# A change to a kernel

A Trainium2 kernel in raw Bass. Each change is traced through the code before it is run; then its result is given, and at the end why.

## The inputs

The reference program's inputs, by name, type and shape:

~~~text
L0_attn_hidden_states: float32 [2, 1024, 256]
L0_attn_Wqkv_w: float32 [4096, 256]
L0_attn_Wqkv_b: float32 [4096]
L0_attn_lambda_q1: float32 [128]
L0_attn_lambda_k1: float32 [128]
L0_attn_lambda_q2: float32 [128]
L0_attn_lambda_k2: float32 [128]
L0_attn_subln_w: float32 [256]
L0_attn_out_w: float32 [256, 2048]
L0_attn_out_b: float32 [256]
L0_ffn_W1: float32 [1024, 256]
L0_ffn_W2: float32 [256, 1024]
L0_ffn_W3: float32 [1024, 256]
L1_attn_Wq: float32 [256, 256]
L1_attn_bq: float32 [256]
L1_attn_Wk: float32 [256, 256]
L1_attn_bk: float32 [256]
L1_attn_Wv: float32 [256, 256]
L1_attn_bv: float32 [256]
L1_attn_Wo: float32 [256, 256]
L1_attn_bo: float32 [256]
L1_ffn_w12: float32 [8, 256, 256]
L1_ffn_w3: float32 [8, 256, 128]
L1_ffn_router_w: float32 [8, 256]
L1_ffn_expert_bias: float32 [8]
L1_ffn_sw1: float32 [1024, 256]
L1_ffn_sw2: float32 [1024, 256]
L1_ffn_sw3: float32 [256, 1024]
~~~

## The kernel

This version passes the check below. Parts that the changes do not touch are left out, as marked.

~~~python
from contextlib import ExitStack
import numpy as np
import concourse.bass as bass
from concourse import mybir
F32 = mybir.dt.float32
F32R = mybir.dt.float32r
BF16 = mybir.dt.bfloat16
ACT = mybir.ActivationFunctionType
ALU = mybir.AluOpType
AX = mybir.AxisListType
P = 128
B, T, HID = 2, 1024, 256
NT = T // P
KC = HID // P
HALF = 512
# ... lines 16 to 19 left out
E0 = 2 * D0
# ... lines 21 to 23 left out
UNITS0 = 12
# ... lines 25 to 30 left out
MAX_ROW = 32
SCALE1 = float(D1 ** -0.5)
CH_F0, CH_SHARED, CH_ROUTED = 8, 8, 8
EXPERTS = 8
CHUNKS = CH_F0 + CH_SHARED + CH_ROUTED
# ... lines 36 to 40 left out
def program(nc, d, ctx):
    def sem(name):
        return ctx.enter_context(nc.semaphore(name))
    def sb(name, shape, dt=F32, scope=ctx):
        return scope.enter_context(nc.sbuf_tensor(name, shape, dt))
    ps = [ctx.enter_context(nc.psum_tensor(f"ps{i}", [P, 2 * HALF], F32)) for i in range(4)]
    ring = [ps[0][:, 0:HALF], ps[0][:, HALF:], ps[1][:, 0:HALF], ps[1][:, HALF:]]
    xt_bank = [ps[2][:, 0:HALF], ps[2][:, HALF:], ps[3][:, 0:HALF], ps[3][:, HALF:]]
    X = sb("X", [P, NT, HID])
    XT_h = sb("XT_h", [P, KC, T], F32R)
    XT_l = sb("XT_l", [P, KC, T], F32R)
    ident = sb("ident", [P, P])
    ident_bf = sb("ident_bf", [P, P], BF16)
    mask_bf = sb("mask_bf", [P, P], BF16)
    rows_bc = sb("rows_bc", [P, 3, HID])
    subln = sb("subln", [P, KC])
    eps_col = sb("eps_col", [P, 1])
    bsel = sb("bsel", [P, 2])
    isum = sb("isum", [P, 32])
    rbias = sb("rbias", [P, EXPERTS])
    first = sb("first", [P, EXPERTS])
# ... lines 62 to 68 left out
    mv = sb("mv", [P, NT, 2])
    sd = sb("sd", [P, NT])
    rstd = sb("rstd", [P, NT])
    with ExitStack() as s:
        mask_raw = sb("mask_raw", [P, P], F32, s)
        lam_in = sb("lam_in", [P, 4, D0], F32, s)
        lam_prod = sb("lam_prod", [P, 2, D0], F32, s)
        lam_sum = sb("lam_sum", [P, 2], F32, s)
        lam_exp = sb("lam_exp", [P, 2], F32, s)
        hada_raw = sb("hada_raw", [P, P], F32, s)
        hada = sb("hada", [P, P], F32R, s)
        w2a = sb("w2a", [P, CH_F0, HID], F32, s)
        w2b = sb("w2b", [P, CH_F0, HID], F32, s)
        w2_h = sb("w2_h", [P, CH_F0, HID], F32R, s)
        w2_l = sb("w2_l", [P, CH_F0, HID], F32R, s)
    with ExitStack() as s:
        O = sb("O", [P, NT, HEADS0, E0], F32, s)
# ... lines 86 to 97 stand in the diff
            PT_l = sb("PT_l", [P, T], F32R, s2)
            sq_junk = ps[3][:, HALF:HALF + E0]
            nmax = sb("nmax", [P, 4, 2], F32, s2)
            lsum = sb("lsum", [P, 4, 2], F32, s2)
            rsum = sb("rsum", [P, 8, 2], F32, s2)
            mixc = sb("mixc", [P, 4], F32, s2)
        with ExitStack() as s2:
            Wo_raw = sb("Wo_raw", [P, 2 * HEADS0, HID], F32, s2)
            Wo_h = sb("Wo_h", [P, 2 * HEADS0, HID], F32R, s2)
            Wo_l = sb("Wo_l", [P, 2 * HEADS0, HID], F32R, s2)
            On = sb("On", [P, HEADS0, E0], F32, s2)
            OT_h = [sb(f"OT_h{i}", [P, 2 * HEADS0, P], F32R, s2) for i in range(2)]
            OT_l = [sb(f"OT_l{i}", [P, 2 * HEADS0, P], F32R, s2) for i in range(2)]
# ... lines 111 to 120 left out
    with ExitStack() as s:
# ... lines 122 to 133 left out
        tb = sb("tb", [P, NT, EXPERTS], F32, s)
        comb_oh = sb("comb_oh", [P, 2, NT, EXPERTS], F32, s)
# ... lines 136 to 141 stand in the diff
        V1 = sb("V1", [P, NT, HID], F32, s)
        Vs = sb("Vs", [P, NT, 4, 32], F32, s)
# ... lines 144 to 153 left out
        rsum1 = sb("rsum1", [P, NT], F32, s)
        OTs = sb("OTs", [P, T], F32, s)
# ... lines 156 to 161 stand in the diff
    wo_in = sem("wo_in")
    w2_out = sem("w2_out")
# ... lines 164 to 169 left out
    pre_dve = sem("pre_dve")
    pre_act = sem("pre_act")
    pre_pe = sem("pre_pe")
    pre_hi = sem("pre_hi")
    w2_ready = sem("w2_ready")
    z_done = sem("z_done")
    ln_st = sem("ln_st")
    ln_ag = sem("ln_ag")
    ln_sd = sem("ln_sd")
    ln_rs = sem("ln_rs")
    ln_done = sem("ln_done")
    xt_ps = sem("xt_ps")
    xt_hi = sem("xt_hi")
    xt_lo = sem("xt_lo")
    xb_done = sem("xb_done")
# ... lines 185 to 189 left out
    pj_dve = sem("pj_dve")
# ... lines 191 to 211 left out
    ot_ps = sem("ot_ps")
    ot_hi = sem("ot_hi")
# ... lines 214 to 219 stand in the diff
    up_mm = sem("up_mm")
    silu_done = sem("silu_done")
    gu_used = sem("gu_used")
# ... lines 223 to 225 left out
    down_mm = sem("down_mm")
# ... lines 227 to 232 left out
    rt_dve = sem("rt_dve")
    ct_ps = sem("ct_ps")
# ... lines 235 to 269 left out
    y1_mm = sem("y1_mm")
# ... lines 271 to 274 left out
    def tile(i, n=P):
        return slice(i * n, (i + 1) * n)
# ... lines 277 to 310 left out
        half = 0 if k < 4 else HALF
        return kb, max(half, kb * P), half + HALF
# ... lines 313 to 326 stand in the diff
            sp.dma_start(bva[:], d["bva"][g].partition_broadcast(P)).then_inc(wa_in, 16)
        def load_wb(g):
# ... lines 329 to 332 left out
        def load_chunk(b, c, j, down):
            cc = b * CHUNKS + c
# ... lines 335 to 347 stand in the diff
                sp.wait_ge(pj_dve, it * UNITS_IT + UNITS_IT)
                load_wa(g + 1)
# ... lines 350 to 352 left out
            with sp.Fori(0, CH_F0 // QUAD) as q:
                sp.wait_ge(z_done, LN_B * b + NT)
# ... lines 355 to 358 left out
            sp.wait_ge(z_done, LN_B * b + 2 * NT)
            load_bb(0)
            with sp.Fori(0, GROUPS1 - 1) as g:
# ... lines 362 to 364 left out
                sp.wait_ge(uk_full, 4 * it + 4)
                sp.wait_ge(uq_full, 4 * it + 4)
# ... lines 367 to 372 stand in the diff
                    sp.dma_start(d["combs"], combT[:]).then_inc(combt_out, 16)
                    sp.wait_ge(combt_out, 16 * b + 16)
                    for e in range(EXPERTS):
                        src = d["combs"].rearrange("(t e) p -> e t p", e=EXPERTS)[e]
                        sp.dma_start(comb_bc[:, e], src.partition_broadcast(P)).then_inc(comb_in, 16)
# ... lines 378 to 382 left out
            sp.wait_ge(ln_done, LN_B * b + LN_B)
            sp.dma_start(d["out"][b].rearrange("(t p) n -> p t n", p=P), X[:]).then_inc(out_done, 16)
        sp.wait_ge(out_done, 16 * B + 1)
    @block.tensor
    def _(pe):
# ... lines 388 to 400 stand in the diff
        def project0(it, u):
            if u == 0:
                pe.wait_ge(wa_lo, it + 1)
            if u < UNITS0:
# ... lines 405 to 407 left out
                for c in range(KC):
                    mm = pass3(pe, ring[u % 4], Wa_h[:, c, w], Wa_l[:, c, w], XT_h[:, c, n], XT_l[:, c, n],
                               c == 0, c == KC - 1)
            else:
                t, w = u - UNITS0, slice(UNITS0 // 2 * P, PROJ0)
# ... lines 413 to 418 left out
        def attn0_group(b, g, last):
            it = b * GROUPS0 + g
            def scores(n):
                h, i = n // NT, n % NT
                if n == 0:
                    pe.wait_ge(pj_dve, UNITS_IT * it + UNITS0)
# ... lines 425 to 471 left out
        def attn0_out(b):
            for i in range(NT + 1):
                if i < NT:
                    pe.wait_ge(on_done, NT * b + i + 1)
                    for q in range(4):
                        if i >= 1:
                            pe.wait_ge(ot_lo, 4 * NT * b + 4 * (i - 1) + q + 1)
# ... lines 479 to 482 left out
                if i >= 1:
                    t = i - 1
                    pe.wait_ge(ot_lo, 4 * NT * b + 4 * t + 4)
                    if t == 0:
                        pe.wait_ge(wo_lo, 4 * b + 4)
                    if t >= 2:
                        pe.wait_ge(z_done, LN_B * b + t - 1)
# ... lines 490 to 493 left out
                    mm.then_inc(y_mm, 1)
        def gate_up(b, c, j):
            cc = b * CHUNKS + c
            pe.wait_ge(fw_lo, cc + 3)
            for h in range(2):
                pe.wait_ge(gu_used, 2 * cc + h + 1)
                for k, ready in ((0, gate_mm), (1, up_mm)):
                    for kc in range(KC):
                        w, n = tile(k * KC + kc), tile(h, HALF)
                        mm = pass3(pe, ps[2 + h][:, tile(k, HALF)], Fw_h[j][:, w], Fw_l[j][:, w],
                                   XT_h[:, kc, n], XT_l[:, kc, n], kc == 0, kc == KC - 1)
                    mm.then_inc(ready, 1)
        def down(b, c, j):
            cc = b * CHUNKS + c
            w = slice(2 * KC * P, FFN_COLS)
            for t in range(NT):
                if t % 4 == 0:
# ... lines 511 to 516 stand in the diff
                for j in range(QUAD):
                    c = q * QUAD + (c0 + j)
                    if not (last and j == QUAD - 1):
                        gate_up(b, c + 1, (j + 1) % QUAD)
                    if j == 0:
                        pe.wait_ge(y_zero, 2 * b + layer + 1)
# ... lines 523 to 528 stand in the diff
            wait_xt(b, 2)
            for t in range(NT):
                if t >= 4:
                    pe.wait_ge(v1_done, NT * b + t - 3)
                for c in range(KC):
                    mm = pass3(pe, ring[t % 4][:, 0:HID], XT_h[:, c, tile(t)], XT_l[:, c, tile(t)], Wv_h[:, 0, c, :],
                               Wv_l[:, 0, c, :], c == 0, c == KC - 1)
                mm.then_inc(v1_mm, 1)
        def stack1(kind, p, h, it, heads_out):
# ... lines 538 to 546 left out
            bank = ps[3][:, HALF:] if kind == "uk" else ps[3][:, 0:HALF]
# ... lines 548 to 550 left out
        def score_piece(H, j, k):
# ... lines 552 to 556 left out
            bank = ps[0][:, tile(k % 2, HALF)]
# ... lines 558 to 567 left out
        def attn1_group(b, g, last):
            it = b * GROUPS1 + g
            def score_piece_t(H, j, k):
# ... lines 571 to 574 left out
                bank, base = ps[1][:, tile(k % 2, HALF)], z - HALF
# ... lines 576 to 624 left out
        def attn1_out(b):
# ... lines 626 to 632 left out
            for t in range(NT):
                pe.wait_ge(o1t_lo, 4 * b + t // 2 + 1)
                for c in range(KC):
                    mm = pass3(pe, ring[t // 2][:, tile(t % 2, HID)], O1T_h[:, c, tile(t)], O1T_l[:, c, tile(t)],
                               Wv_h[:, 1, c, :], Wv_l[:, 1, c, :], c == 0, c == KC - 1)
                mm.then_inc(y1_mm, 1)
        def router(b):
            pe.wait_ge(rw_lo, b + 1)
            wait_xt(b, 3)
            for h in range(2):
                for c in range(KC):
                    n = tile(h, HALF)
                    mm = pass3(pe, ps[0][:, n], Rw_h[:, c, :], Rw_l[:, c, :], XT_h[:, c, n], XT_l[:, c, n],
                               c == 0, c == KC - 1)
                mm.then_inc(lg_mm, 1)
            for t in range(NT):
                if t % 4 == 0:
# ... lines 650 to 667 stand in the diff
                attn0_group(b, g, False)
            attn0_group(b, GROUPS0 - 1, True)
# ... lines 670 to 692 left out
    def _(act):
        def x_parts(b, k):
            for j in range(NT // 2):
                act.wait_ge(xt_ps, LN_B // 2 * b + 4 * k + j + 1)
# ... lines 697 to 704 stand in the diff
            nc.scalar.mul(ba[:, 2:6], ba[:, 2:6], SCALE0)
            nc.scalar.mul(Wa_raw[:, :, q], Wa_raw[:, :, q], SCALE0).then_inc(wa_scaled, 1)
            act.wait_ge(wa_scaled, it + 1)
            nc.scalar.copy(Wa_h[:], Wa_raw[:]).then_inc(wa_hi, 1)
        def take0(it, u):
            if u < UNITS0:
                act.wait_ge(pj_mm, UNITS_IT * it + u + 1)
                dst = K_h[:, u // 2, tile(u % 2, HALF)] if u < 4 else \
                    Q_h[:, (u - 4) // 4, (u - 4) // 2 % 2, tile(u % 2, HALF)]
                nc.scalar.activation(dst, ring[u % 4], ACT.Identity, bias=ba[:, u // 2:u // 2 + 1]).then_inc(pj_hi, 1)
        def attn0_group(b, g, last):
            it = b * GROUPS0 + g
            def high(n):
                w = (n % NT + 1) * P
                act.wait_ge(pt_ps, STEPS0 * it + n + 1)
                nc.scalar.copy(PT_h[:, 0:w], ps[2][:, 0:w]).then_inc(pt_hi, 1)
# ... lines 721 to 725 left out
            for s in range(STEPS0):
# ... lines 727 to 733 left out
                if s < V_STEPS:
                    for t in (2 * s, 2 * s + 1):
                        act.wait_ge(pj_dve, UNITS_IT * it + UNITS0 + t + 1)
                        nc.scalar.copy(V_h[:, t, :], O[:, t, bass.ds(g * 2 + 1, 1), :]).then_inc(v_hi, 1)
# ... lines 738 to 752 left out
        def attn0_out(b):
            act.wait_ge(or_dve, 2 * b + 1)
            nc.scalar.activation(ssq[:], orstd[:], ACT.Sqrt).then_inc(or_act, 1)
# ... lines 756 to 758 left out
            for i in range(NT):
                for q in range(4):
                    act.wait_ge(ot_ps, 4 * NT * b + 4 * i + q + 1)
                    nc.scalar.copy(OT_h[i % 2][:, tile(q, 4), :],
                                   ring[q].rearrange("p (c n) -> p c n", c=4)).then_inc(ot_hi, 1)
        def ffn_split(b, c, j):
            cc = b * CHUNKS + c
            act.wait_ge(fw_in[j % 2], b * (CHUNKS * 16) + (c + (2 - j % 2)) * 16)
            nc.scalar.copy(Fw_h[j][:], Fw_raw[j % 2][:]).then_inc(fw_hi, 1)
        def ffn(b, c0, chunks, routed_from):
            def body(q, last, routed=False):
                for j in range(QUAD):
# ... lines 771 to 774 left out
                    act.wait_ge(down_mm, cc + 1)
                    for h in range(2):
                        act.wait_ge(gate_mm, 2 * cc + h + 1)
                        act.wait_ge(gu_used, 2 * cc + h + 1)
                        nc.scalar.activation(silu_g[h][:], ps[2 + h][:, 0:HALF], ACT.Silu).then_inc(silu_done, 1)
                        if routed:
                            act.wait_ge(hm_done, 2 * (b * EXPERTS + (c - (CH_F0 + CH_SHARED))) + h + 1)
                        else:
                            act.wait_ge(gu_used, 2 * cc + h + 3)
# ... lines 784 to 795 left out
        def stack1(kind, p, h, it):
            done = 4 * it + 2 * p + h
            if kind == "uq":
# ... lines 799 to 801 left out
                nc.scalar.activation(st_q[:], ps[3][:, 0:HALF], ACT.Identity, bias=bb[:, p:p + 1]).then_inc(uq_full, 1)
                act.wait_ge(uq_full, done + 1)
                nc.scalar.mul(neg_q[:], st_q[:], bsel[:, 0:1]).then_inc(uq_neg, 1)
            elif kind == "zk":
                act.wait_ge(uk_full, done + 1)
                nc.scalar.mul(neg_k[:], st_k[:], bsel[:, 1:2]).then_inc(uk_neg, 1)
        def max_rows(H, j, h):
            rows = slice(j % 2 * SLOT1 + MAX_ROW, j % 2 * SLOT1 + MAX_ROW + 2)
            act.wait_ge(nt_ps, 2 * H + h + 1)
            nc.scalar.copy(QS[rows, j, tile(h, HALF)], ps[3][rows, 0:HALF]).then_inc(n_done, 1)
        def attn1_group(b, g, last):
            it = b * GROUPS1 + g
            for j in range(4):
# ... lines 815 to 818 left out
                for kind, n in slot1(j, last):
                    if kind == "t":
# ... lines 821 to 824 left out
                        nc.scalar.activation(PT[:, n, a - (z - HALF):], ps[1][:, n % 2 * HALF + a - (z - HALF):(n % 2 + 1) * HALF],
                                             ACT.Exp, scale=SCALE1).then_inc(t_used, 1)
# ... lines 827 to 830 left out
                    elif kind == "c" and n == 0:
                        act.wait_ge(pv1_done, 3 * H + 1 + 3)
                        nc.scalar.copy(OTs[:, 0:HALF], ps[2][:, 0:HALF]).then_inc(ots_done[0], 1)
# ... lines 834 to 838 left out
        def router(b):
            act.wait_ge(rw_in, 16 * b + 16)
            nc.scalar.copy(Rw_h[:], Rw_raw[:]).then_inc(rw_hi, 1)
# ... lines 842 to 857 stand in the diff
            attn0_group(b, GROUPS0 - 1, True)
            attn0_out(b)
# ... lines 860 to 880 left out
    def _(dve):
        def x_parts(b, k):
            for j in range(NT // 2):
                dve.wait_ge(xt_hi, LN_B // 2 * b + 4 * k + j + 1)
                n = tile(j, 2 * P)
                nc.vector.tensor_tensor(XT_l[:, :, n], xt_bank[j].rearrange("p (c n) -> p c n", c=KC),
                                        XT_h[:, :, n].bitcast(F32), ALU.subtract).then_inc(xt_lo, 1)
        def residual(b, k, t, y):
            nc.vector.tensor_tensor(X[:, t, :], y, X[:, t, :], ALU.add).then_inc(z_done, 1)
# ... lines 890 to 906 stand in the diff
            at += (tile(u % 2, HALF),)
            dve.wait_ge(pj_hi, UNITS0 * it + u + 1)
            nc.vector.scalar_tensor_tensor(out=l[at], in0=ring[u % 4], scalar=ba[:, u // 2:u // 2 + 1],
                                           in1=h[at].bitcast(F32), op0=ALU.add,
                                           op1=ALU.subtract).then_inc(pj_dve, 1)
        def attn0_group(b, g, last):
            it = b * GROUPS0 + g
            def mix(n):
                dve.wait_ge(exp_done[1], STEPS0 * it + n + 1)
                nc.vector.reciprocal(rsum[:, n % 8, :], lsum[:, n % 4, :]).then_inc(rsum_ready, 1)
# ... lines 917 to 920 left out
            def low(n):
                w = (n % NT + 1) * P
                dve.wait_ge(pt_hi, STEPS0 * it + n + 1)
                nc.vector.tensor_tensor(PT_l[:, 0:w], ps[2][:, 0:w], PT_h[:, 0:w].bitcast(F32),
                                        ALU.subtract).then_inc(pt_lo, 1)
# ... lines 926 to 930 left out
            for s in range(STEPS0):
# ... lines 932 to 939 left out
                if s < V_STEPS:
                    for t in (2 * s, 2 * s + 1):
                        dve.wait_ge(pj_mm, UNITS_IT * it + UNITS0 + t + 1)
                        nc.vector.tensor_tensor(O[:, t, bass.ds(g * 2 + 1, 1), :],
                                                ring[t % 2 * 2 + 1][:, 0:E0].unsqueeze(1), bva[:].unsqueeze(1),
                                                ALU.add).then_inc(pj_dve, 1)
# ... lines 946 to 955 left out
        def attn0_out(b):
            dve.wait_ge(sq_done, STEPS0 * GROUPS0 * b + STEPS0 * GROUPS0 + 1)
            nc.vector.tensor_scalar(orstd[:], ssq[:], 1.0 / E0, EPS, ALU.mult, ALU.add).then_inc(or_dve, 1)
            dve.wait_ge(or_act, b + 1)
            nc.vector.reciprocal(orstd[:], ssq[:]).then_inc(or_dve, 1)
            dve.wait_ge(or_dve, 2 * b + 2)
            def normalise(i):
                if i >= 1:
                    dve.wait_ge(ot_ps, 4 * NT * b + 4 * i)
                for h in range(HEADS0):
                    ins = nc.vector.tensor_scalar(On[:, h, :], O[:, i, h, :], orstd[:, h * NT + i:h * NT + i + 1], None,
                                                  ALU.mult)
                ins.then_inc(on_done, 1)
            normalise(0)
            for q in range(4):
                dve.wait_ge(wo_hi, 4 * b + q + 1)
                n = tile(q, 4)
# ... lines 973 to 994 stand in the diff
                    dve.wait_ge(ct_copy, b + 1)
                for p in ps[0:2]:
                    last = nc.vector.memset(p[:], 0.0)
                last.then_inc(y_zero, 1)
            with dve.Fori(0, chunks // QUAD) as q:
                for j in range(QUAD):
                    c = q * QUAD + (c0 + j)
                    cc = b * CHUNKS + c
                    for h in range(2):
# ... lines 1004 to 1007 left out
                        nc.vector.tensor_tensor(Hf[j % 2][:, n], ps[2 + h][:, HALF:], silu_g[h][:],
                                                ALU.mult).then_inc(gu_used, 1)
                        if routed:
                            dve.wait_ge(gu_used, 2 * cc + h + 3)
                            dve.wait_ge(comb_in, EXPERTS * 16 * b + EXPERTS * 16)
                            nc.vector.tensor_tensor(Hf[j % 2][:, n], Hf[j % 2][:, n],
# ... lines 1014 to 1025 stand in the diff
                dve.wait_ge(bb_in, 32 * it + 32)
                dve.wait_ge(u_mm, 2 * done + 1)
                dve.wait_ge(ks_done, done + 1)
                nc.vector.scalar_tensor_tensor(out=st_k[:], in0=ps[3][:, HALF:], scalar=bb[:, 2 + p:3 + p],
                                               in1=alibi[:, p, n], op0=ALU.add, op1=ALU.add).then_inc(uk_full, 1)
            elif kind == "zq":
                dve.wait_ge(uq_neg, done + 1)
                for r in range(2):
                    rows = tile(r, SLOT1)
                    ins = nc.vector.tensor_tensor(QS[rows, 2 * p + r, n], st_q[rows, :], neg_q[rows, :].bitcast(F32), ALU.add)
                ins.then_inc(qs_done, 1)
        def row_max(H, k):
            i, a, z, _ = a_piece(k)
            dst = nmax1[:, i:i + 1] if i < 4 else nmax1_part[:, k % 2, i - 4:i - 3]
# ... lines 1040 to 1054 left out
            nc.vector.tensor_tensor(low, full, high.bitcast(F32), ALU.subtract).then_inc(nm_lo, 1)
        def attn1_group(b, g, last):
            it = b * GROUPS1 + g
            def output(H, j):
                o = ps[3][:, HALF:HALF + NT * 32].rearrange("p (t e) -> p t e", t=NT)
                dve.wait_ge(o_ps, H + 1)
                nc.vector.reciprocal(rsum1[:], o[:, :, D1]).then_inc(rs1_done, 1)
                dve.wait_ge(rs1_done, H + 1)
                nc.vector.tensor_tensor(O1[:, :, bass.ds(g * 4 * D1 + j * D1, D1)], o[:, :, 0:D1],
                                        rsum1[:].unsqueeze(2).to_broadcast([P, NT, D1]), ALU.mult).then_inc(o1_done, 1)
            for j in range(4):
                H = it * 4 + j
                for kind, n in slot1(j, last):
# ... lines 1068 to 1071 left out
                    elif kind == "c" and n == 1:
                        dve.wait_ge(pv1_done, 3 * H + 3 + 3)
                        nc.vector.tensor_copy(OTs[:, HALF:], ps[2][:, HALF:]).then_inc(ots_done[1], 1)
# ... lines 1075 to 1078 left out
        def attn1_out(b):
            for j in range(NT // 2):
                dve.wait_ge(o1t_hi, 4 * b + j + 1)
                n = tile(j, 2 * P)
# ... lines 1083 to 1094 stand in the diff
                nc.vector.tensor_copy(LG[:, tile(h, HALF)], ps[0][:, tile(h, HALF)]).then_inc(lg_copy, 1)
            dve.wait_ge(sig_exp, b + 1)
            done = [0]
            def then(ins):
                done[0] += 1
                ins.then_inc(rt_dve, 1)
                dve.wait_ge(rt_dve, R_B * b + done[0])
            def over_e(a):
                return a[:].unsqueeze(2).to_broadcast([P, NT, EXPERTS])
            def over_t(a):
                return a[:].unsqueeze(1).to_broadcast([P, NT, EXPERTS])
            def pick_first_best(vals, tmp, dst):
                then(nc.vector.tensor_reduce(tm[:], vals, AX.X, ALU.max))
# ... lines 1108 to 1110 left out
                then(nc.vector.tensor_tensor(dst, tmp, over_e(tm), ALU.is_equal))
            then(nc.vector.tensor_scalar(ta[:], ta[:], 1.0, None, ALU.add))
            then(nc.vector.reciprocal(sc[:], ta[:]))
            then(nc.vector.tensor_tensor(sel[:], sc[:], over_t(rbias), ALU.add))
            pick_first_best(sel[:], ta[:], oh)
            then(nc.vector.scalar_tensor_tensor(out=sel[:], in0=oh, scalar=-1e30, in1=sel[:], op0=ALU.mult,
                                                op1=ALU.add))
            pick_first_best(sel[:], ta[:], tb[:])
            then(nc.vector.tensor_tensor(oh, oh, tb[:], ALU.add))
            then(nc.vector.tensor_tensor(sc[:], sc[:], oh, ALU.mult))
            then(nc.vector.tensor_reduce(tm[:], sc[:], AX.X, ALU.add))
            then(nc.vector.tensor_scalar(tm[:], tm[:], 1e-9, None, ALU.add))
            then(nc.vector.reciprocal(tm[:], tm[:]))
            then(nc.vector.tensor_tensor(comb, sc[:], over_e(tm), ALU.mult))
# ... lines 1125 to 1150 stand in the diff
        dve.wait_ge(pre_dve, 14)
        with dve.Fori(0, B) as b:
            x_parts(b, 0)
            for u in range(UNITS0):
                take0(b * GROUPS0, u)
            with dve.Fori(0, GROUPS0 - 1) as g:
# ... lines 1157 to 1167 stand in the diff
            nc.vector.memset(nmax1_cols[:].bitcast(F32), 0.0).then_inc(qs_zero, 1)
            for t in range(NT):
                dve.wait_ge(v1_mm, NT * b + t + 1)
                nc.vector.tensor_tensor(V1[:, t, :], ring[t % 4][:, 0:HID], rows_bc[:, 2, :], ALU.add).then_inc(v1_done, 1)
            nc.vector.memset(ps[2][:, 0:HALF], 0.0).then_inc(o_zero, 1)
# ... lines 1173 to 1177 left out
                    row_max(b * HEADS1, n)
            with dve.Fori(0, GROUPS1 - 1) as g:
# ... lines 1180 to 1192 stand in the diff
            return nc.gpsimd.tensor_tensor(dst, full, high.bitcast(F32), ALU.subtract)
        def split_wa(it):
            pool.wait_ge(wa_hi, it + 1)
            low(Wa_l[:], Wa_raw[:], Wa_h[:]).then_inc(wa_lo, 1)
# ... lines 1197 to 1202 stand in the diff
                        low(V_l[:, t, :].unsqueeze(1), O[:, t, bass.ds(g * 2 + 1, 1), :],
                            V_h[:, t, :].unsqueeze(1)).then_inc(v_lo, 1)
# ... lines 1205 to 1209 left out
                                        ALU.mult).then_inc(mix_scaled, 1)
                pool.wait_ge(mix_scaled, STEPS0 * it + n + 1)
# ... lines 1212 to 1220 stand in the diff
            pool.nop(nofuse=True)
            for q in range(4):
                for c in range(KC):
                    w = Wo_raw[:, tile(q, 4), :].rearrange("p (h c) n -> p c h n", c=KC)[:, c]
                    nc.gpsimd.tensor_scalar(w, w, subln[:, c:c + 1], 1.0, ALU.mult, ALU.mult).then_inc(wo_scaled, 1)
        def ffn(b, c0, chunks):
            def split(c, j):
                pool.wait_ge(fw_hi, b * CHUNKS + c + 1)
                low(Fw_l[j][:], Fw_raw[j % 2][:], Fw_h[j][:]).then_inc(fw_lo, 1)
            def body(q, last):
                for j in range(QUAD):
# ... lines 1232 to 1234 left out
                    for h in range(2):
                        n = tile(h, HALF)
                        pool.wait_ge(h_hi, 2 * (b * CHUNKS + c) + h + 1)
# ... lines 1238 to 1243 left out
        def stack1(p, h, it):
            pool.wait_ge(uk_neg, 4 * it + 2 * p + h + 1)
            nc.gpsimd.tensor_tensor(KS[:, p, tile(h, HALF)], st_k[:], neg_k[:].bitcast(F32), ALU.add).then_inc(ks_done, 1)
# ... lines 1247 to 1261 left out
        pool.sem_inc(gu_used, 2)
        pool.sem_inc(down_mm, 2)
# ... lines 1264 to 1267 left out
            pool.sem_inc(free, 1)
        pool.sem_inc(out_done, 1)
# ... lines 1270 to 1276 stand in the diff
            ffn(b, 0, CH_F0)
            pool.wait_ge(wv_hi, b + 1)
# ... lines 1279 to 1285 left out
                head_values(j, j * D1)
            with pool.Fori(0, GROUPS1 - 1) as g:
# ... lines 1288 to 1294 stand in the diff
            ffn(b, CH_F0, CH_SHARED + CH_ROUTED)
def kernel(**inputs):
# ... lines 1297 to 1300 left out
    def rows(w):
        return w.T.reshape(-1, P, w.shape[0]).transpose(1, 0, 2)
    w, bias = a["L0_attn_Wqkv_w"], a["L0_attn_Wqkv_b"]
    nq, nk = 2 * HEADS0 * D0, 2 * GROUPS0 * D0
    wa, ba, bva = [], [], []
    for g in [*range(GROUPS0), 0]:
        k, v = slice(nq + g * E0, nq + (g + 1) * E0), slice(nq + nk + g * E0, nq + nk + (g + 1) * E0)
        q = slice(g * 2 * E0, (g + 1) * 2 * E0)
# ... lines 1309 to 1314 left out
    for g in range(GROUPS1):
        cols, bcols = np.zeros((HID, 4 * P), f32), np.zeros((4 * P,), f32)
        for s, (wn, bn) in enumerate((("L1_attn_Wq", "L1_attn_bq"), ("L1_attn_Wk", "L1_attn_bk"))):
            for j in range(4):
                src = slice((4 * g + j) * D1, (4 * g + j + 1) * D1)
# ... lines 1320 to 1327 left out
    bsel = np.zeros((P, 2), f32)
# ... lines 1329 to 1349 left out
    hada = np.ones((1, 1), f32)
    while hada.shape[0] < P:
        hada = np.block([[hada, hada], [hada, -hada]])
    arrays = {
# ... lines 1354 to 1362 left out
        "isum": np.tile(np.eye(32, dtype=f32), (4, 1)),
# ... lines 1364 to 1374 left out
    d["combs"] = nc.dram_tensor("combs", (NT * EXPERTS, P), F32, kind="Internal").ap()
# ... lines 1376 to 1378 left out
~~~

## The check

Each version is built for the chip and then run in the instruction-level simulator with its race detector on. The run must end, and the outputs must be finite and agree with the reference within bounds. A version can fail by a data race, a semaphore race, a deadlock, NaN or inf, wrong values, a read of memory that it has not written, or a refusal by the build. The simulator fills memory that was never written with NaN and refuses most reads of bytes that still belong to an earlier tile.

## Change 1, to the kernel above

~~~diff
--- before.py
+++ after.py
@@ -86,12 +86,12 @@
         ssq = sb("ssq", [P, HEADS0 * NT], F32, s)
         orstd = sb("orstd", [P, HEADS0 * NT], F32, s)
         with ExitStack() as s2:
-            V_h = sb("V_h", [P, NT, E0], F32R, s2)
-            V_l = sb("V_l", [P, NT, E0], F32R, s2)
             K_h = sb("K_h", [P, 2, T], F32R, s2)
             K_l = sb("K_l", [P, 2, T], F32R, s2)
             Q_h = sb("Q_h", [P, 2, 2, T], F32R, s2)
             Q_l = sb("Q_l", [P, 2, 2, T], F32R, s2)
+            V_h = sb("V_h", [P, NT, E0], F32R, s2)
+            V_l = sb("V_l", [P, NT, E0], F32R, s2)
             E1 = [sb(f"E1_{i}", [P, T], F32, s2) for i in range(2)]
             E2 = [sb(f"E2_{i}", [P, T], F32, s2) for i in range(2)]
             PT_h = sb("PT_h", [P, T], F32R, s2)
@@ -136,6 +136,7 @@
         comb, oh = comb_oh[:, 0], comb_oh[:, 1]
         tm = sb("tm", [P, NT], F32, s)
         combT = sb("combT", [NT * EXPERTS, P], F32, s)
+        Xn = sb("Xn", [P, NT, HID], F32, s)
     with ExitStack() as s:
         bb = sb("bb", [P, 4], F32, s)
         alibi = sb("alibi", [P, 2, T], F32, s)
@@ -156,6 +157,7 @@
         O1 = sb("O1", [P, NT, HID], F32, s)
         O1T_h, O1T_l = QS[:, 0:KC], QS[:, KC:2 * KC]
     const_in = sem("const_in")
+    w2_in = sem("w2_in")
     x_in = sem("x_in")
     out_done = sem("out_done")
     wa_in = sem("wa_in")
@@ -214,6 +216,7 @@
     ot_lo = sem("ot_lo")
     y_mm = sem("y_mm")
     y_zero = sem("y_zero")
+    y_bank = sem("y_bank")
     fw_hi = sem("fw_hi")
     fw_lo = sem("fw_lo")
     gate_mm = sem("gate_mm")
@@ -313,14 +316,10 @@
     LN_B = 4 * NT
     UNITS_IT = UNITS0 + NT
     R_B = 20
+    CONSTS = 9
     block = ctx.enter_context(nc.Block())
     @block.sync
     def _(sp):
-        for t, src in ((ident, "ident"), (mask_raw, "mask"), (hada_raw, "hada"), (bsel, "bsel"), (isum, "isum"),
-                       (subln, "subln"), (w2a, "w2")):
-            sp.dma_start(t[:], d[src]).then_inc(const_in, 16)
-        for t, src in ((rows_bc, "rows"), (lam_in, "lam"), (rbias, "rbias"), (first, "first")):
-            sp.dma_start(t[:], d[src].partition_broadcast(P)).then_inc(const_in, 16)
         def load_wa(g):
             sp.dma_start(Wa_raw[:], d["wa"][g]).then_inc(wa_in, 16)
             sp.dma_start(ba[:], d["ba"][g]).then_inc(wa_in, 16)
@@ -335,13 +334,21 @@
             sp.wait_ge(fw_lo, cc + 1)
             sp.dma_start(Fw_raw[j % 2][:, 0:2 * KC * P], d["fa"][c]).then_inc(fw_in[j % 2], 16)
             sp.dma_start(Fw_raw[j % 2][:, 2 * KC * P:], down).then_inc(fw_in[j % 2], 16)
+        def load_x(b):
+            sp.dma_start(Xn[:], d["x"][b].rearrange("(t p) n -> p t n", p=P)).then_inc(x_in, 16)
+        sp.dma_start(w2a[:], d["w2"]).then_inc(w2_in, 16)
+        sp.dma_start(hada_raw[:], d["hada"]).then_inc(w2_in, 16)
+        load_x(0)
+        for t, src in ((ident, "ident"), (mask_raw, "mask"), (bsel, "bsel"), (isum, "isum"),
+                       (subln, "subln")):
+            sp.dma_start(t[:], d[src]).then_inc(const_in, 16)
+        for t, src in ((rows_bc, "rows"), (lam_in, "lam"), (rbias, "rbias"), (first, "first")):
+            sp.dma_start(t[:], d[src].partition_broadcast(P)).then_inc(const_in, 16)
         load_wa(0)
         sp.wait_ge(w2_ready, 4)
         sp.dma_start(d["w2s"].rearrange("c p n -> p c n"), w2b[:]).then_inc(w2_out, 16)
         sp.wait_ge(w2_out, 16)
         with sp.Fori(0, B) as b:
-            sp.wait_ge(out_done, 16 * b + 1)
-            sp.dma_start(X[:], d["x"][b].rearrange("(t p) n -> p t n", p=P)).then_inc(x_in, 16)
             with sp.Fori(0, GROUPS0) as g:
                 it = b * GROUPS0 + g
                 sp.wait_ge(wa_lo, it + 1)
@@ -367,6 +374,7 @@
                 load_bb(g + 1)
             sp.wait_ge(z_done, LN_B * b + 3 * NT)
             sp.dma_start(Rw_raw[:], d["rw"]).then_inc(rw_in, 16)
+            load_x(B - 1)
             for c in range(CH_SHARED):
                 if c == QUAD:
                     sp.wait_ge(ct_copy, b + 1)
@@ -388,13 +396,15 @@
         def transpose_x(b, k):
             for j in range(NT // 2):
                 if k == 0:
+                    pe.wait_ge(const_in, CONSTS * 16)
                     pe.wait_ge(x_in, 16 * b + 16)
+                    pe.wait_ge(gu_used, 2 * CHUNKS * b + 2)
                 else:
                     pe.wait_ge(ln_done, LN_B * b + NT * (k - 1) + 2 * j + 2)
                 for c in range(KC):
                     for r in range(2):
                         mm = nc.tensor.transpose(xt_bank[j][:, c * 2 * P + r * P:c * 2 * P + (r + 1) * P],
-                                                 X[:, 2 * j + r, tile(c)], ident[:])
+                                                 (X if k else Xn)[:, 2 * j + r, tile(c)], ident[:])
                 mm.then_inc(xt_ps, 1)
         def wait_xt(b, k):
             pe.wait_ge(xt_lo, LN_B // 2 * b + 4 * k + 4)
@@ -511,6 +521,8 @@
                     pe.wait_ge(h_lo, 2 * cc + t // 4 + 5)
                 mm = pass3(pe, ring[t // 2][:, tile(t % 2, HID)], H_h[j % 2][:, tile(t)], H_l[j % 2][:, tile(t)],
                            Fw_h[j][:, w], Fw_l[j][:, w], False, True, skip_group_check=True)
+                if t in (1, 3, 5):
+                    mm.then_inc(y_bank, 1)
             mm.then_inc(down_mm, 1)
         def ffn(b, layer, c0, chunks):
             def body(q, last):
@@ -523,6 +535,10 @@
                     down(b, c, j)
             wait_xt(b, 2 * layer + 1)
             gate_up(b, c0, 0)
+            if layer == 1:
+                pe.wait_ge(rt_dve, R_B * b + R_B)
+                nc.tensor.transpose(ps[0][:, 0:P], comb_oh[:].rearrange("p a t e -> p (a t e)"),
+                                    ident[:]).then_inc(ct_ps, 1)
             quads(pe, chunks // QUAD, body)
         def attn1_values(b):
             pe.wait_ge(wv_lo, b + 1)
@@ -650,18 +666,16 @@
                     pe.wait_ge(lg_copy, 2 * b + t // 4 + 1)
                 mm = nc.tensor.transpose(ps[1][:, tile(t)], LG[:, tile(t)], ident[:])
             mm.then_inc(lg_t, 1)
-            pe.wait_ge(rt_dve, R_B * b + R_B)
-            nc.tensor.transpose(ps[0][:, 0:P], comb_oh[:].rearrange("p a t e -> p (a t e)"),
-                                ident[:]).then_inc(ct_ps, 1)
-        pe.wait_ge(pre_dve, 13)
+        pe.wait_ge(pre_dve, 8)
         for q in range(4):
             n = tile(q, 2)
             nc.tensor.matmul(ring[q], hada[:], w2_h[:, n, :], start=True, stop=False)
             nc.tensor.matmul(ring[q], hada[:], w2_l[:, n, :], start=False, stop=True).then_inc(pre_pe, 1)
-        pe.wait_ge(w2_ready, 4)
         with pe.Fori(0, B) as b:
             transpose_x(b, 0)
             wait_xt(b, 0)
+            pe.wait_ge(w2_ready, 4)
+            pe.wait_ge(pre_dve, 13)
             for u in range(UNITS0):
                 project0(b * GROUPS0, u)
             with pe.Fori(0, GROUPS0 - 1) as g:
@@ -697,8 +711,9 @@
                 nc.scalar.activation(XT_h[:, :, tile(j, 2 * P)], xt_bank[j].rearrange("p (c n) -> p c n", c=KC),
                                      ACT.Copy).then_inc(xt_hi, 1)
         def ln_sqrt(b, k):
-            act.wait_ge(ln_ag, LN_B * b + NT * k + NT)
-            nc.scalar.activation(sd[:], mv[:, :, 1], ACT.Sqrt, bias=eps_col[:]).then_inc(ln_sd, 1)
+            for h in range(2):
+                act.wait_ge(ln_ag, LN_B * b + NT * k + 4 * h + 4)
+                nc.scalar.activation(sd[:, tile(h, 4)], mv[:, tile(h, 4), 1], ACT.Sqrt, bias=eps_col[:]).then_inc(ln_sd, 1)
         def split_wa(it):
             act.wait_ge(wa_in, 48 * it + 48)
             q = slice(2 * D0, UNITS0 // 2 * D0)
@@ -842,16 +857,18 @@
             act.wait_ge(lg_t, b + 1)
             nc.scalar.activation(ta[:], ps[1][:].rearrange("p (t n) -> p t n", t=NT)[:, :, 0:EXPERTS], ACT.Exp,
                                  scale=-1.0).then_inc(sig_exp, 1)
-        act.wait_ge(pre_dve, 6)
-        nc.scalar.activation(lam_exp[:], lam_sum[:], ACT.Exp).then_inc(pre_act, 1)
         for q in range(4):
             act.wait_ge(pre_pe, q + 1)
             nc.scalar.mul(w2b[:, tile(q, 2), :], ring[q].rearrange("p (c n) -> p c n", c=2),
                           float((CH_F0 * P) ** -0.5)).then_inc(w2_ready, 1)
         split_wa(0)
+        act.wait_ge(pre_dve, 13)
+        nc.scalar.activation(lam_exp[:], lam_sum[:], ACT.Exp).then_inc(pre_act, 1)
         with act.Fori(0, B) as b:
             x_parts(b, 0)
             for u in range(UNITS0):
+                if u == UNITS0 - 1:
+                    act.wait_ge(xb_done, 2 * b + 1)
                 take0(b * GROUPS0, u)
             with act.Fori(0, GROUPS0 - 1) as g:
                 attn0_group(b, g, False)
@@ -890,17 +907,32 @@
         def stats(b, k, t):
             dve.wait_ge(z_done, LN_B * b + NT * k + t + 1)
             nc.vector.bn_stats(st[:, t, :], X[:, t, :]).then_inc(ln_st, 1)
-        def layernorm(b, k):
-            dve.wait_ge(ln_st, LN_B * b + NT * k + NT)
+        def moments(b, k, h):
+            dve.wait_ge(ln_st, LN_B * b + NT * k + 4 * h + 4)
             dve.nop(nofuse=True)
-            for t in range(NT):
+            for t in range(4 * h, 4 * h + 4):
                 nc.vector.bn_aggr(mv[:, t, :], st[:, t, :]).then_inc(ln_ag, 1)
-            dve.wait_ge(ln_sd, 4 * b + k + 1)
-            nc.vector.reciprocal(rstd[:], sd[:]).then_inc(ln_rs, 1)
-            dve.wait_ge(ln_rs, 4 * b + k + 1)
-            for t in range(NT):
+        def layernorm(b, k, h):
+            n = 8 * b + 2 * k + h + 1
+            dve.wait_ge(ln_sd, n)
+            nc.vector.reciprocal(rstd[:, tile(h, 4)], sd[:, tile(h, 4)]).then_inc(ln_rs, 1)
+            dve.wait_ge(ln_rs, n)
+            for t in range(4 * h, 4 * h + 4):
                 nc.vector.tensor_scalar(X[:, t, :], X[:, t, :], mv[:, t, 0:1], rstd[:, t:t + 1], ALU.subtract,
                                         ALU.mult).then_inc(ln_done, 1)
+        def add_norm(b, k, wait_tile, y):
+            for t in range(NT):
+                wait_tile(t)
+                residual(b, k, t, y(t))
+                if t >= 1:
+                    stats(b, k, t - 1)
+                if t == 4:
+                    moments(b, k, 0)
+                if t == 5:
+                    layernorm(b, k, 0)
+            stats(b, k, NT - 1)
+            moments(b, k, 1)
+            layernorm(b, k, 1)
         def take0(it, u):
             h, l = (K_h, K_l) if u < 4 else (Q_h, Q_l)
             at = (slice(None), u // 2) if u < 4 else (slice(None), (u - 4) // 4, (u - 4) // 2 % 2)
@@ -973,22 +1005,18 @@
                 nc.vector.tensor_tensor(Wo_l[:, n, :], Wo_raw[:, n, :], Wo_h[:, n, :].bitcast(F32),
                                         ALU.subtract).then_inc(wo_lo, 1)
             dve.wait_ge(xb_done, 2 * b + 1)
-            for i in range(NT + 1):
-                if i < NT:
-                    for q in range(4):
-                        dve.wait_ge(ot_hi, 4 * NT * b + 4 * i + q + 1)
-                        n = tile(q, 4)
-                        nc.vector.tensor_tensor(OT_l[i % 2][:, n, :], ring[q].rearrange("p (c n) -> p c n", c=4),
-                                                OT_h[i % 2][:, n, :].bitcast(F32), ALU.subtract).then_inc(ot_lo, 1)
-                if i + 1 < NT:
-                    normalise(i + 1)
-                if i >= 1:
-                    t = i - 1
-                    dve.wait_ge(y_mm, NT * b + t + 1)
-                    residual(b, 0, t, ps[3][:, t % 2 * HALF:t % 2 * HALF + HID])
-                    if t >= 1:
-                        stats(b, 0, t - 1)
-            stats(b, 0, NT - 1)
+            def next_tile(t):
+                for i in (0, 1) if t == 0 else (t + 1,):
+                    if i < NT:
+                        for q in range(4):
+                            dve.wait_ge(ot_hi, 4 * NT * b + 4 * i + q + 1)
+                            n = tile(q, 4)
+                            nc.vector.tensor_tensor(OT_l[i % 2][:, n, :], ring[q].rearrange("p (c n) -> p c n", c=4),
+                                                    OT_h[i % 2][:, n, :].bitcast(F32), ALU.subtract).then_inc(ot_lo, 1)
+                    if i + 1 < NT:
+                        normalise(i + 1)
+                dve.wait_ge(y_mm, NT * b + t + 1)
+            add_norm(b, 0, next_tile, lambda t: ps[3][:, t % 2 * HALF:t % 2 * HALF + HID])
         def ffn(b, layer, c0, chunks, routed):
             if not routed:
                 if layer == 1:
@@ -1014,12 +1042,12 @@
                                                     comb_bc[:, bass.ds(q * QUAD + j, 1), tile(h, 4)]
                                                     .rearrange("p e t n -> p (e t n)"), ALU.mult).then_inc(hm_done, 1)
         def ffn_out(b, k, c_end):
-            dve.wait_ge(down_mm, b * CHUNKS + c_end + 2)
-            for t in range(NT):
-                residual(b, k, t, ring[t // 2][:, tile(t % 2, HID)])
-                if t >= 1:
-                    stats(b, k, t - 1)
-            stats(b, k, NT - 1)
+            def bank(t):
+                if t < 6:
+                    dve.wait_ge(y_bank, 3 * CHUNKS * b + 3 * c_end - 2 + t // 2)
+                else:
+                    dve.wait_ge(down_mm, b * CHUNKS + c_end + 2)
+            add_norm(b, k, bank, lambda t: ring[t // 2][:, tile(t % 2, HID)])
         def stack1(kind, p, h, it):
             done, n = 4 * it + 2 * p + h, tile(h, HALF)
             if kind == "uk":
@@ -1083,12 +1111,8 @@
                 nc.vector.tensor_tensor(O1T_l[:, :, n], xt_bank[j].rearrange("p (c n) -> p c n", c=KC),
                                         O1T_h[:, :, n].bitcast(F32), ALU.subtract).then_inc(o1t_lo, 1)
             dve.wait_ge(xb_done, 2 * b + 2)
-            for t in range(NT):
-                dve.wait_ge(y1_mm, NT * b + t // 2 * 2 + 2)
-                residual(b, 2, t, ring[t // 2][:, tile(t % 2, HID)])
-                if t >= 1:
-                    stats(b, 2, t - 1)
-            stats(b, 2, NT - 1)
+            add_norm(b, 2, lambda t: dve.wait_ge(y1_mm, NT * b + t // 2 * 2 + 2),
+                     lambda t: ring[t // 2][:, tile(t % 2, HID)])
         def router(b):
             for h in range(2):
                 dve.wait_ge(lg_mm, 2 * b + h + 1)
@@ -1125,26 +1149,27 @@
             assert done[0] == R_B
             dve.wait_ge(ct_ps, b + 1)
             nc.vector.tensor_copy(combT[:], ps[0][0:NT * EXPERTS, 0:P]).then_inc(ct_copy, 1)
-        dve.wait_ge(const_in, 176)
+        dve.wait_ge(w2_in, 32)
+        src, dst = w2a, w2b
+        for n, h in enumerate((1, 2, 4)):
+            v, o = (a[:].rearrange("p (g r h) n -> p g r (h n)", r=2, h=h) for a in (src, dst))
+            nc.vector.tensor_tensor(o[:, :, 0], v[:, :, 0], v[:, :, 1], ALU.add).then_inc(pre_dve, 1)
+            nc.vector.tensor_tensor(o[:, :, 1], v[:, :, 0], v[:, :, 1], ALU.subtract).then_inc(pre_dve, 1)
+            dve.wait_ge(pre_dve, 2 + 2 * n)
+            src, dst = dst, src
+        nc.vector.tensor_copy(hada[:], hada_raw[:]).then_inc(pre_dve, 1)
+        nc.vector.tensor_copy(w2_h[:], src[:]).then_inc(pre_hi, 1)
+        dve.wait_ge(pre_hi, 1)
+        nc.vector.tensor_tensor(w2_l[:], src[:], w2_h[:].bitcast(F32), ALU.subtract).then_inc(pre_dve, 1)
+        dve.wait_ge(const_in, CONSTS * 16)
         nc.vector.memset(eps_col[:], EPS).then_inc(pre_dve, 1)
         nc.vector.tensor_copy(ident_bf[:], ident[:]).then_inc(pre_dve, 1)
         nc.vector.tensor_copy(mask_bf[:], mask_raw[:]).then_inc(pre_dve, 1)
-        nc.vector.tensor_copy(hada[:], hada_raw[:]).then_inc(pre_dve, 1)
         for k in range(2):
             nc.vector.tensor_tensor_reduce(out=lam_prod[:, k, :], in0=lam_in[:, 2 * k, :], in1=lam_in[:, 2 * k + 1, :],
                                            scale=1.0, scalar=0.0, op0=ALU.mult, op1=ALU.add,
                                            accum_out=lam_sum[:, k:k + 1]).then_inc(pre_dve, 1)
         nc.vector.tensor_scalar(subln[:], subln[:], 1.0 - LAMBDA_INIT, None, ALU.mult)
-        src, dst = w2a, w2b
-        for n, h in enumerate((1, 2, 4)):
-            v, o = (a[:].rearrange("p (g r h) n -> p g r (h n)", r=2, h=h) for a in (src, dst))
-            nc.vector.tensor_tensor(o[:, :, 0], v[:, :, 0], v[:, :, 1], ALU.add).then_inc(pre_dve, 1)
-            nc.vector.tensor_tensor(o[:, :, 1], v[:, :, 0], v[:, :, 1], ALU.subtract).then_inc(pre_dve, 1)
-            dve.wait_ge(pre_dve, 8 + 2 * n)
-            src, dst = dst, src
-        nc.vector.tensor_copy(w2_h[:], src[:]).then_inc(pre_hi, 1)
-        dve.wait_ge(pre_hi, 1)
-        nc.vector.tensor_tensor(w2_l[:], src[:], w2_h[:].bitcast(F32), ALU.subtract).then_inc(pre_dve, 1)
         dve.wait_ge(pre_act, 1)
         nc.vector.scalar_tensor_tensor(out=neglam[:], in0=lam_exp[:, 1:2], scalar=-LAMBDA_INIT, in1=lam_exp[:, 0:1],
                                        op0=ALU.add, op1=ALU.subtract).then_inc(pre_dve, 1)
@@ -1157,11 +1182,9 @@
                 attn0_group(b, g, False)
             attn0_group(b, GROUPS0 - 1, True)
             attn0_out(b)
-            layernorm(b, 0)
             x_parts(b, 1)
             ffn(b, 0, 0, CH_F0, False)
             ffn_out(b, 1, CH_F0)
-            layernorm(b, 1)
             x_parts(b, 2)
             nc.vector.memset(Vs[:], 1.0).then_inc(qs_zero, 1)
             nc.vector.memset(QS[:].bitcast(F32), 0.0).then_inc(qs_zero, 1)
@@ -1180,13 +1203,11 @@
                 attn1_group(b, g, False)
             attn1_group(b, GROUPS1 - 1, True)
             attn1_out(b)
-            layernorm(b, 2)
             x_parts(b, 3)
             router(b)
             ffn(b, 1, CH_F0, CH_SHARED, False)
             ffn(b, 1, CH_F0 + CH_SHARED, CH_ROUTED, True)
             ffn_out(b, 3, CHUNKS)
-            layernorm(b, 3)
     @block.gpsimd
     def _(pool):
         def low(dst, full, high):
@@ -1197,6 +1218,8 @@
         def attn0_group(b, g):
             it = b * GROUPS0 + g
             for n in range(STEPS0):
+                if n == 0:
+                    pool.wait_ge(xb_done, 2 * b + 1)
                 if n < V_STEPS:
                     for t in (2 * n, 2 * n + 1):
                         pool.wait_ge(v_hi, NT * it + t + 1)
@@ -1212,9 +1235,8 @@
                 nc.gpsimd.tensor_tensor(e1, e1, e2, ALU.add).then_inc(p_ready, 1)
                 if n == NT:
                     split_wa(it + 1)
-        def add_bias(b, k, row):
-            pool.wait_ge(xt_ps, LN_B // 2 * b + 4 * k + 4)
-            nc.gpsimd.tensor_tensor(X[:], X[:], rows_bc[:, row, :].unsqueeze(1).to_broadcast([P, NT, HID]),
+        def add_bias(src, row):
+            nc.gpsimd.tensor_tensor(X[:], src[:], rows_bc[:, row, :].unsqueeze(1).to_broadcast([P, NT, HID]),
                                     ALU.add).then_inc(xb_done, 1)
         def attn0_out(b):
             pool.wait_ge(wo_in, 64 * b + 64)
@@ -1270,7 +1292,10 @@
         pool.sem_inc(sq_done, 1)
         split_wa(0)
         with pool.Fori(0, B) as b:
-            add_bias(b, 0, 0)
+            pool.wait_ge(const_in, CONSTS * 16)
+            pool.wait_ge(x_in, 16 * b + 16)
+            pool.wait_ge(out_done, 16 * b + 1)
+            add_bias(Xn, 0)
             with pool.Fori(0, GROUPS0) as g:
                 attn0_group(b, g)
             attn0_out(b)
@@ -1288,7 +1313,8 @@
                 attn1_group(b, g)
             for h in range(2):
                 stack1(1, h, b * GROUPS1 + (GROUPS1 - 1))
-            add_bias(b, 2, 1)
+            pool.wait_ge(xt_ps, LN_B // 2 * b + 12)
+            add_bias(X, 1)
             pool.wait_ge(rw_in, 16 * b + 16)
             pool.wait_ge(rw_hi, b + 1)
             low(Rw_l[:], Rw_raw[:], Rw_h[:]).then_inc(rw_lo, 1)
~~~

### Trace

1. Hunks in order.
- V_h and V_l move behind Q_l.
- Xn is added (8 KiB per partition) to the router/FFN scope; new semaphores w2_in, y_bank; CONSTS = 9.
- SP: w2a, hada_raw and `load_x(0)` go first, then the constants. The x load at the top of the b loop, with its `out_done` wait, goes. `load_x(B - 1)` comes after the Rw load.
- PE: transpose_x reads Xn for k = 0 with new waits; down() increments y_bank; the comb transpose moves into ffn; preamble waits are regrouped.
- ACT: ln_sqrt in halves, lam_exp later, an xb_done wait at u = 11.
- DVE: moments/layernorm in halves, add_norm, next_tile, ffn_out by bank, preamble reordered.
- Pool: add_bias from Xn, xb_done wait in attn0_group.

2. Preamble counts. w2_in gets 2 x 16 = 32, and the DVE waits for 32. Constants: 5 plain + 4 broadcast = 9, 144. pre_dve: 6 butterflies, hada 7, w2_l 8, then eps 9, ident_bf 10, mask_bf 11, lam 12 and 13, neglam 14. PE waits 8 for hada/w2_h/w2_l, ACT waits 13 for lam_sum, and DVE ends at 14. The butterfly waits 2, 4, 6 fit. All agree.

3. y_bank: 3 increments per chunk. After chunk c_end-1 starts, the base is 3(c_end-1), so bank 0 is done at 3c_end-2, as in `3 * c_end - 2 + t // 2`. Tiles 6 and 7 wait on down_mm. PE then writes other banks than DVE reads. Closed.

4. Does layernorm(b,0,0) at t = 5 in attn0_out block? ACT reaches ln_sqrt only after copying OT tile 7. That needs ot_ps of tile 7, hence `on_done` 8. At t = 5 next_tile handles i = 6 and calls normalise(7) first; PE's y for t = 5 needs z_done 4, already met. At t = 0, i = 0 and 1 run, with normalise(1), normalise(2), before the y_mm wait; PE transposes tile 1 after ot_lo of tile 0, so it proceeds. OT_l[0] is rewritten at t = 1, after y_mm 1. No cycle.

5. ln_sqrt: ln_sd goes up twice per norm, and n = 8b + 2k + h + 1 matches. ln_ag thresholds 4 and 8 per norm match. Closed.

6. Moved comb transpose: gate_up writes ps[2] or ps[3], the transpose ps[0]. rt_dve R_B comes after LG was copied from ps[0], and the y_zero memset waits `ct_copy`. gate_up's first chunk needs gu_used from earlier chunks only. No deadlock.

7. Second batch: PE transposes Xn after `gu_used, 2 * CHUNKS * b + 2`, when ps[2] and ps[3] have been read. Projection into the ring waits xt_lo, which DVE issues after ffn_out. Pool waits `out_done, 16 * b + 1` before overwriting X. x_in reaches 16, 32, and an unused 48 at the end. Closed.

8. Xn against the attention scope. Scopes opened one after another reuse addresses. The wait at u = 11 plus pj_hi protects the last Q_l unit and everything after it (V_h, V_l, E1...). Whether Xn starts at or above that unit depends on lines 111 to 120 and 122 to 133, left out. No verdict from this.

9. What went with the removed x load? Before the change SP did `sp.wait_ge(w2_out, 16)` and only then loaded x. PE waited x_in before transposing, and DVE waited on PE's results, so every layer-0 write of the DVE came after the w2s store had finished reading w2b. Now load_x(0) is issued before that store. Which bytes depend on this? The preamble scope and the O scope both open right after rstd, so they start at one base. mask_raw 512, lam_in 2048 (D0 = 128, from K tiles of E0 = 256), lam_prod 1024, two small tiles, hada_raw 512, hada 512: about 4.6 KiB. w2a takes 8 KiB, so w2b lies at about 12.6 to 20.6 KiB. O is the first tile of its scope: [NT, HEADS0, E0] fp32, 8 KiB per t, 1 KiB per head. O[:, 2, 1, :] is at 17 to 18 KiB: inside w2b.

10. Who writes O first? DVE at it = 0: `nc.vector.tensor_tensor(O[:, t, bass.ds(g * 2 + 1, 1), :]` after `pj_mm`. Is any wait behind it fed by SP after w2_out?
- PE project0: `wa_lo` 1, fed by load_wa(0), issued before the store.
- transpose_x: const_in 144, x_in 16, gu_used 2: all from DMAs issued before the store, or Pool's own increments.
- PE `w2_ready` 4: ACT has written w2b, which is when the store may start, not end.
- ACT u = 11: xb_done, from const_in, x_in and out_done 1 (Pool's sem_inc).
- SP's next load, load_wa(1), waits `pj_dve` 20, which is after the V tiles of it = 0.

So no printed path leads from the store's completion to this O write. Same-queue order does not help either: the loads were issued earlier, and the Trainium skill states that only the full semaphore count shows a DMA finished.

11. Could a left-out wait cover it? w2_out is waited on only by SP in the printed lines. The unprinted step lines (932 to 939, 413 to 418) were written when the x_in chain already gave the order. The same missing edge covers later O tiles until load_wa(1) is consumed. In time the store probably ends earlier, so values would come out right; the fault is the missing order, a DMA read against a DVE write.

12. Ranking. Steps 2 to 7 close. Step 8 is open for lack of lines and would also be a race. Step 9 is present on every schedule as an unordered pair: the w2s store reads w2b while DVE may write O in the same SBUF bytes. The forecast is a data race on w2b/O.

Verdict before the run: it fails with a data race (chance of passing: 24 in 100).

### Result

The version failed with a data race.

~~~text
RaceCondition: Single-core race (core 0)
WRITE(O) without proper synchronization with prior op READ(w2b) that updates w2_out to 16, but this WRITE only waited on w2_out >= 0. The prior op is SDMA packets on HWDGE queue of SP (qSPDynamicHW) engines 0,1,2,3,4,5,6,7,8,9,10,11,12,13,14,15 (#15 on engine 0).
Prior Instruction I-68 :  SP DMACopy wait:S[w2_ready]>=4 out=[dt.float32@w2s_set:[[256, 128], [32768, 8], [1, 256]]] in=[dt.float32@w2b_set:[[2048, 128], [256, 8], [1, 256]]] queue=qSPDynamicHW mode=Copy oob_is_err=True cce_op=AluOpType.bypass single_packet=False ant_dge_precooked=True  update:S[w2_out]+=16
Current Instruction I-7955 : DVE TensorTensor out=[dt.float32@O_set:R[DVE_tmp_7960][[16384, 128], [1, 256]]] in=[dt.float32@ps0_set+512:[[1024, 128], [1, 256]], dt.float32@bva_set:[[256, 128], [1, 256]]] op=AluOpType.add  update:S[pj_dve]++1
~~~

## Trying a fix

Steps 9 to 11 found this fault: I-68 is the SP store reading w2b, which later raises w2_out by 16; I-7955 is the DVE add writing O, with no wait on w2_out. That first DVE write needs the edge, so the wait belongs before the DVE loop.

~~~diff
--- before.py
+++ after.py
@@ -1175,4 +1175,5 @@
                                        op0=ALU.add, op1=ALU.subtract).then_inc(pre_dve, 1)
         dve.wait_ge(pre_dve, 14)
+        dve.wait_ge(w2_out, 16)
         with dve.Fori(0, B) as b:
             x_parts(b, 0)
~~~

The DVE cannot write O until all 16 increments of w2_out have arrived. The store needs only w2_ready 4, which rests on pre_pe and pre_dve 8, all raised before this wait, so no cycle forms; w2_out reaches 16 once and stays there. The early x load remains. The likely remaining risk is a second fault, such as Xn's overlap with the attention tiles, whose offset rests on lines left out; it weighs moderately. Chance of passing: 84 in 100.

The patched version passed the check.

The run confirms that the missing wait on `w2_out` was the fault the detector reported, and shows neither a deadlock nor a second fault; the patched version was not run on a chip. The wait cures the fault but adds more order than needed: `x_parts(b, 0)` and the `take0` units do not write w2b's bytes, yet lose their overlap with the store. By the printed lines the same wait would suffice after the `take0` loop, before `attn0_group`.

## Why change 1 failed

The rule that decides the case is on the Trainium skill's DMA page: a DMA's data is settled only at its full semaphore count. Before the change the first V write had that order by way of SP: the x load came after `sp.wait_ge(w2_out, 16)`, PE waited on x_in, and DVE on PE. On a chip, too, a late store could read V values into w2s; whether timing ever permits it is not run.

The trace in hindsight. Steps 9 and 10 decided it, and the message bears them out. Step 8 (Xn against the attention tiles) and step 11 (a covering wait in unseen step lines) rested on left-out lines. The message closes step 11: the write had no w2_out wait. The patched version, which still has the Xn load and the u = 11 wait, reports nothing for step 8, and no deadlock for steps 4 and 6. Step 11's remark that values would come out right is a guess that no run tested.

To carry over. When a load is moved ahead of a store and its completion wait, check which later writes into reused SBUF got their order after that store only through the moved load's semaphore, and order those writes after the store in another way, for example by a wait for its full count on the writing engine.
